# A change to a kernel

A Trainium2 kernel in raw Bass. Each change is traced through the code before it is run; then its result is given, and at the end why.

## The inputs

From the reference program:

~~~python
kernel_name = 'mk_metaformer_d2_conv_nhwc768_r2_d189d4'
~~~

The reference program's inputs, by name, type and shape:

~~~text
x: float32 [1, 32, 32, 384]
L0_conv_qkv_w: float32 [384, 1152]
L0_conv_qkv_b: float32 [1152]
L0_conv_proj_w: float32 [384, 384]
L0_conv_proj_b: float32 [384]
L0_conv_rel_pos_h: float32 [63, 32]
L0_conv_rel_pos_w: float32 [63, 32]
L0_ffn_Wr: float32 [384, 8]
L0_ffn_br: float32 [8]
L0_ffn_Wgu: float32 [8, 384, 768]
L0_ffn_bgu: float32 [8, 768]
L0_ffn_Wd: float32 [8, 384, 384]
L0_ffn_bd: float32 [8, 384]
L1_conv_w_qkv: float32 [640, 384]
L1_conv_w_out: float32 [384, 384]
L1_ffn_Wg_s: float32 [1, 384, 768]
L1_ffn_Wu_s: float32 [1, 384, 768]
L1_ffn_Wd_s: float32 [1, 768, 384]
L1_ffn_Wg_r: float32 [8, 384, 768]
L1_ffn_Wu_r: float32 [8, 384, 768]
L1_ffn_Wd_r: float32 [8, 768, 384]
L1_ffn_W_router: float32 [384, 8]
L1_ffn_expert_bias: float32 [8]
~~~

## The kernel

This version passes the check below. Parts that the changes do not touch are left out, as marked.

~~~python
from contextlib import ExitStack
import concourse.bass as bass
from concourse import mybir
F32 = mybir.dt.float32
F32R = mybir.dt.float32r
I32 = mybir.dt.int32
U32 = mybir.dt.uint32
ACT = mybir.ActivationFunctionType
ALU = mybir.AluOpType
AX = mybir.AxisListType
P = 128
GRID = 32
T = GRID * GRID
NT = T // P
C = 384
KC = C // P
D = 32
G = P // D
QK_SCALE = D ** -0.5
REL_SCALE = D ** 0.5
BANK = 512
HALF = T // BANK
WIN = 7
MASKED = -float(2 ** 100)
E = 8
TOP = 2
ALPHA, LIMIT = 1.702, 7.0
ROUTED_BLOCKS = (TOP * T + E * (P - 1)) // P
REL = 2 * GRID - 1
class Steps:
    def __init__(self, eng, sem):
        self.eng, self.sem, self.n, self.off = eng, sem, 0, None
    def value(self):
        return self.n if self.off is None else self.off + self.n
    def wait(self, ins):
        self.n += 1
        ins.then_inc(self.sem, 1)
        self.eng.wait_ge(self.sem, self.value())
    def enter(self, turn, per_turn):
        self.first, self.per = self.n, per_turn
        self.off = turn * per_turn
    def leave(self, turns):
        assert self.n - self.first == self.per
        self.off = None
        self.n = self.first + self.per * turns
class Moe:
    def __init__(self, layer, inner, shared):
        self.layer, self.I, self.shared = layer, inner, shared
        self.IC = inner // P
        self.ordinals = E + shared
        self.first_routed = NT * shared
        self.blocks = self.first_routed + ROUTED_BLOCKS
        self.loads = 2 if shared else 4
        self.blocks_before = 0
        self.loads_before = 0
def build(nc, x, qkv_w, qk_b, v_b, proj_w, proj_b, rel_both, Wr0, br0, Wgu0, bgu0, Wd0, bd0,
# ... lines 57 to 60 left out
    def sb(name, shape, dt=F32):
        size = 2 if dt == mybir.dt.bfloat16 else 4
        for n in shape[1:]:
            size *= n
        t = nc.alloc_sbuf_tensor_at(name, shape, dt, offset=base[0])
        base[0] += size + (-size) % 64
        top[0] = max(top[0], base[0])
        return t
# ... lines 69 to 71 left out
    with ctx:
        def sem(name):
            return ctx.enter_context(nc.semaphore(name))
        X = sb("X", [P, NT, C])
# ... lines 76 to 79 left out
        XnT = sb("XnT", [P, KC, T])
        ident = sb("ident", [P, P])
        before = sb("before", [P, P])
# ... lines 83 to 106 left out
        place = sb("place", [P, NT, E])
# ... lines 108 to 118 left out
        v_bias = sb("v_bias", [P, C])
        p_bias = sb("p_bias", [P, C])
        relh_bd = sb("relh_bd", [P, REL, G])
        relw_bd = sb("relw_bd", [P, REL, G])
        rel_t = sb("rel_t", [P, 2, REL])
        V = sb("V", [P, NT, C])
# ... lines 125 to 128 left out
        QA = sb("QA", [P, 2, G, T], F32R)
        KA = sb("KA", [P, 2, G, T], F32R)
        QKB = sb("QKB", [P, 2, 2, G, T], F32R)
        assert base[0] <= nc.sbuf_usable_end, base[0]
        part = {}
        for n, name in enumerate(("q_hi", "q_lo", "k_hi", "k_lo", "rh_hi", "rh_lo", "rw_hi", "rw_lo")):
            part[name] = nc.alloc_sbuf_tensor_at(f"part_{name}", [P, KC, T], F32R, offset=parts_base + n * 4 * KC * T)
        spare = parts_base + 4 * (2 * 2 * G * T + 2 * G * T)
        q32 = nc.alloc_sbuf_tensor_at("q32", [P, KC, T], F32, offset=spare)
        key_const = nc.alloc_sbuf_tensor_at("key_const", [P, T], F32, offset=spare + 4 * KC * T)
        Wqkv = nc.alloc_sbuf_tensor_at("Wqkv", [P, KC, 3 * C], F32, offset=spare + 4 * G * T)
# ... lines 140 to 163 left out
        PS = ctx.enter_context(nc.psum_tensor("PS", [P, 8, BANK], F32))
        xs = nc.dram_tensor("block_rows_in", [(NT + ROUTED_BLOCKS) * P, C], F32, kind="Internal").ap()
        ys = nc.dram_tensor("block_rows_out", [(NT + ROUTED_BLOCKS) * P, C], F32, kind="Internal").ap()
        key_rows = nc.dram_tensor("key_rows", [P, T], F32, kind="Internal").ap()
        zero_rows = nc.dram_tensor("zero_rows", [2 * D, T], F32, kind="Internal").ap()
        mask_rows = nc.dram_tensor("mask_rows", [P, T], F32, kind="Internal").ap()
        part_rows = {name: nc.dram_tensor(f"rows_{name}", [KC, P, T], F32, kind="Internal").ap() for name in part}
        x_in = sem("x_in")
        const_in = sem("const_in")
        pool_const = sem("pool_const")
        rel_in = sem("rel_in")
        rel_ready = sem("rel_ready")
        const_stored = sem("const_stored")
# ... lines 177 to 185 left out
        job_psum = sem("job_psum")
        job_act = sem("job_act")
        job_dve = sem("job_dve")
        hi_act = sem("hi_act")
        q_split = sem("q_split")
        parts_stored = sem("parts_stored")
        a_in = [sem("a_in0"), sem("a_in1")]
        b_in = [sem("b_in0"), sem("b_in1")]
        max_psum = sem("max_psum")
        max_done = sem("max_done")
        nmax_psum = sem("nmax_psum")
        nmax_act = sem("nmax_act")
# ... lines 198 to 228 left out
        added = sem("added")
        out_done = sem("out_done")
        block = ctx.enter_context(nc.Block())
        A_DMAS = [[28, 28, 24], [24, 12, 8]]
        B_DMAS = [[20, 20, 16], [16, 8, 4]]
        def placed(dmas, layer, c):
            return 16 * sum(dmas[la][ch] for la in range(2) for ch in range(KC)
                            if (la, ch) <= (layer, c) and ch % 2 == c % 2)
        HI_JOBS = 16 + KC * HALF
        JOBS = [2 * KC * HALF + NT + 16, (KC + 1) * HALF + NT]
        def jobs(layer):
            q = [("q", c, h) for c in range(KC) for h in range(HALF)]
            k = [("k", c, h) for c in range(KC if layer == 0 else 1) for h in range(HALF)]
            v = [("v", t, 0) for t in range(NT)]
            rel = [("relh", n, 0) for n in range(8)] + [("relw", n, 0) for n in range(8)]
            every = q + (rel if layer == 0 else []) + k + v
            assert len(every) == JOBS[layer]
            return every
        def by_act(kind):
            return kind == "q"
        def units(layer):
            out = []
            for half in range(HALF):
                for kt in range(NT):
                    lo, hi = (0, NT - 1) if layer == 0 else (kt - 1, kt + 1)
                    lo, hi = max(lo, 4 * half), min(hi, 4 * half + 3)
                    if lo <= hi:
                        out.append((half, kt, (lo - 4 * half) * P, (hi + 1 - 4 * half) * P))
            return out
        def rel_views(kind, half, a, bank):
            src = PS[:, bank, 0:4 * KC * GRID].rearrange("p (r c n) -> p c r n", r=4, c=KC)
            if kind == "relh":
                return part[f"rh_{half}"][:, :, a * P:(a + 1) * P].rearrange("p c (r n) -> p c r n", r=4), src
            return part[f"rw_{half}"][:, :, :].rearrange("p c (n r) -> p c r n", r=GRID)[:, :, 4 * a:4 * a + 4, :], src
        U = [len(units(0)), len(units(1))]
        PV_BEFORE = [0, KC * U[0]]
        TILES = G * NT
        def keys_of(layer, qt):
            return (0, T) if layer == 0 else (max(qt - 1, 0) * P, min(qt + 2, NT) * P)
        def tiles_at(layer, u):
            return range(TILES * u // U[layer], TILES * (u + 1) // U[layer])
        for layer in range(2):
            assert tiles_at(layer, U[layer] // 2)[0] == TILES // 2
        def evacuated(eng, layer, n):
            done = jobs(0) if layer else []
            mine = done + jobs(layer)[:n + 1]
            kind = jobs(layer)[n][0]
            count = sum(by_act(j[0]) == by_act(kind) for j in mine)
            eng.wait_ge(job_act if by_act(kind) else job_dve, count)
        def flat(bank, banks):
            return PS[:, bank:bank + banks, :].rearrange("p b n -> p (b n)")
        @block.sync
        def _(sp):
            x_view = x.rearrange("(t p) c -> p t c", p=P)
            for t in range(NT):
                sp.dma_start(X[:, t, :], x_view[:, t, :]).then_inc(x_in, 16)
            sp.dma_start(router_w[:, 0], Wr0.rearrange("(k p) e -> p k e", p=P)).then_inc(const_in, 16)
            sp.dma_start(router_w[:, 1], Wr1.rearrange("(k p) e -> p k e", p=P)).then_inc(const_in, 16)
            sp.dma_start(router_b[:, 0], br0.partition_broadcast(P)).then_inc(const_in, 16)
            sp.dma_start(router_b[:, 1], br1.partition_broadcast(P)).then_inc(const_in, 16)
            for layer in range(2):
                if layer == 0:
                    sp.dma_start(Wqkv[:, :, :], qkv_w.rearrange("(k p) n -> p k n", p=P)).then_inc(wqkv_in[0], 16)
                    sp.dma_start(qk_bias[:, :], qk_b).then_inc(wqkv_in[0], 16)
                    sp.dma_start(v_bias[:, :], v_b.partition_broadcast(P)).then_inc(wqkv_in[0], 16)
                    sp.dma_start(p_bias[:, :], proj_b.partition_broadcast(P)).then_inc(wqkv_in[0], 16)
                    sp.dma_start(Wproj[:, :, :], proj_w.rearrange("(k p) n -> p k n", p=P)).then_inc(wqkv_in[0], 16)
# ... lines 296 to 302 left out
                if layer == 0:
                    sp.wait_ge(pool_const, 2)
                    sp.dma_start(key_rows[D:P, :], key_const[D:P, :]).then_inc(const_stored, 16)
                    sp.dma_start(mask_rows[D:3 * D, :], mask_const[D:3 * D, :]).then_inc(const_stored, 16)
                    for n in range(2):
                        sp.dma_start(zero_rows[D * n:D * n + D, :], mask_const[0:D, :]).then_inc(const_stored, 16)
                    sp.wait_ge(const_stored, 16 * 4)
                chunks = {"q": KC, "rh": KC, "rw": KC, "k": KC if layer == 0 else 1}
                sp.wait_ge(q_split, KC * (layer + 1))
                kinds = [j[0] for j in jobs(layer)]
                for name, kind in (("q", None), ("rh", "relh"), ("rw", "relw"), ("k", "k")):
                    if kind and kind not in kinds:
                        continue
                    if kind:
                        evacuated(sp, layer, len(kinds) - 1 - kinds[::-1].index(kind))
                    n = chunks[name]
                    for half in ("hi", "lo"):
                        sp.dma_start(part_rows[f"{name}_{half}"][0:n].rearrange("c p t -> p c t"),
                                     part[f"{name}_{half}"][:, 0:n, :].bitcast(F32)).then_inc(parts_stored, 16)
                sp.wait_ge(parts_stored, 16 * (8 if layer == 0 else 12))
                def place(dst, src, done):
                    sp.dma_start(dst.bitcast(F32), src).then_inc(done, 16)
                def head(name, c, g):
                    rows = slice(D * g, D * g + D) if name[0] in "qk" else slice(g, P, G)
                    return part_rows[name][c, rows, :]
                def place_a(c):
                    s, done, n = c % 2, a_in[c % 2], 0
                    for g in range(G):
                        todo = [(QA[0:D, s, g, :], head("q_hi", c, g)), (QA[3 * D:P, s, g, :], head("q_lo", c, g))]
                        if layer == 0:
                            todo += [(QA[D:2 * D, s, g, :], head("rh_hi", c, g)), (QA[2 * D:3 * D, s, g, :], head("rw_hi", c, g))]
                        elif c < 2:
                            todo += [(QA[D:3 * D, s, g, :], mask_rows[D:3 * D, :])]
                        if layer == 0 or c == 0:
                            todo += [(KA[0:D, s, g, :], head("k_hi", c, g)), (KA[3 * D:P, s, g, :], head("k_hi", c, g))]
                            if c < 2:
                                todo += [(KA[D:3 * D, s, g, :], key_rows[D:3 * D, :])]
                        for dst, src in todo:
                            place(dst, src, done)
                        n += len(todo)
                    assert n == A_DMAS[layer][c], n
                def place_b(c):
                    s, done, n = c % 2, b_in[c % 2], 0
                    for g in range(G):
                        todo = [(QKB[0:D, s, 0, g, :], head("q_hi", c, g))]
                        if layer == 0:
                            todo += [(QKB[D:2 * D, s, 0, g, :], head("rh_lo", c, g)), (QKB[2 * D:3 * D, s, 0, g, :], head("rw_lo", c, g))]
                        if layer == 0 or c == 0:
                            todo += [(QKB[0:D, s, 1, g, :], head("k_lo", c, g))]
                            if c < 2:
                                todo += [(QKB[D:P, s, 1, g, :], key_rows[D:P, :])]
                        if layer == 1 and c < 2:
                            todo += [(QKB[D:3 * D, s, 0, g, :], zero_rows)]
                        for dst, src in todo:
                            place(dst, src, done)
                        n += len(todo)
                    assert n == B_DMAS[layer][c], n
                place_a(0)
                place_b(0)
                place_a(1)
                sp.wait_ge(job_psum, JOBS[0] if layer == 0 else JOBS[0] + JOBS[1])
                place_b(1)
                sp.wait_ge(pv_done, PV_BEFORE[layer] + U[layer])
                place_a(2)
# ... lines 367 to 380 left out
                def load(b):
                    sp.dma_start(xb[:, b % 2, :], xs[bass.ds(b * P, P), :]).then_inc(xb_in[b % 2], 16)
                def load_waiting(b, par):
                    sp.wait_ge(bT_psum, m.blocks_before + b - 1)
                    sp.dma_start(xb[:, par, :], xs[bass.ds(b * P, P), :]).then_inc(xb_in[par], 16)
                def store(b, par):
                    sp.wait_ge(y_dve, m.blocks_before + b + 1)
                    sp.dma_start(ys[bass.ds(b * P, P), :], yb[:, par, :]).then_inc(y_stored[par], 16)
# ... lines 389 to 394 left out
                def step(b, par, more=True):
                    if more:
                        load_waiting(b + 2, par)
                    store(b, par)
                def steps(lo, hi):
                    for b in range(lo, hi):
                        step(b, b % 2, b + 2 < m.blocks)
# ... lines 402 to 421 left out
        @block.gpsimd
        def _(pool):
            st = Steps(pool, pool_step)
            st.wait(pool.memset(relh_bd[:, :, :], 0.0))
            st.wait(pool.memset(relw_bd[:, :, :], 0.0))
            st.wait(pool.memset(ident[:, :], 0.0))
            st.wait(pool.affine_select(out=ident[:, :], in_=ident[:, :], compare_op=ALU.not_equal, fill=1.0,
                                       base=0, pattern=[[-1, P]], channel_multiplier=1))
            st.wait(pool.memset(ones[:, :], 1.0))
            st.wait(pool.affine_select(out=before[:, :], in_=ones[:, :], compare_op=ALU.is_gt, fill=0.0,
                                       base=0, pattern=[[1, P]], channel_multiplier=-1))
            st.wait(pool.iota(iota_e[:, :], pattern=[[1, E]], base=0, channel_multiplier=0,
# ... lines 434 to 457 left out
                                               base=start + WIN - 1 - (GRID - 1), pattern=pat(slope),
                                               channel_multiplier=1))
            pool.sem_inc(pool_const, 1)
            pool.wait_ge(rel_in, 16 * G)
            for g in range(G):
                rows = slice(D * g, D * g + D)
                st.wait(pool.tensor_scalar(relh_bd[rows, :, g], rel_t[rows, 0, :], REL_SCALE, None, ALU.mult))
                st.wait(pool.tensor_scalar(relw_bd[rows, :, g], rel_t[rows, 1, :], REL_SCALE, None, ALU.mult))
            pool.sem_inc(rel_ready, 1)
            for layer in range(2):
                if stop_after <= 2 * layer + 1:
                    break
# ... lines 470 to 473 left out
                def load_weights(gate_up, down, slot):
                    for n, src in enumerate(gate_up):
                        width = 2 * m.I // len(gate_up)
                        pool.dma_start(Wgu[layer][:, slot, :, n * width:(n + 1) * width],
                                       src.rearrange("(k p) n -> p k n", p=P)).then_inc(w_in, 16)
                    pool.dma_start(Wd[layer][:, slot], down.rearrange("(k p) n -> p k n", p=P)).then_inc(w_in, 16)
                WIN_LOAD = 16 * (3 if m.shared else 4)
                w_before = 0 if layer == 0 else 16 * 4 * E
                def expert(e, slot):
                    if m.shared:
                        load_weights([Wg_r[bass.ds(e, 1)].rearrange("a k n -> (a k) n"),
                                      Wu_r[bass.ds(e, 1)].rearrange("a k n -> (a k) n")],
                                     Wd_r[bass.ds(e, 1)].rearrange("a k n -> (a k) n"), slot)
                    else:
                        load_weights([Wgu0[bass.ds(e, 1)].rearrange("a k n -> (a k) n")],
                                     Wd0[bass.ds(e, 1)].rearrange("a k n -> (a k) n"), slot)
                        pool.dma_start(bgu[0][:, slot, :], bgu0[bass.ds(e, 1)].rearrange("a n -> (a n)").partition_broadcast(P)).then_inc(w_in, 16)
                        pool.dma_start(bd[0][:, slot, :], bd0[bass.ds(e, 1)].rearrange("a n -> (a n)").partition_broadcast(P)).then_inc(w_in, 16)
# ... lines 492 to 525 left out
        def _(act):
            def ln_and_transposes(n):
                act.wait_ge(var_ready, n + 1)
                act.activation(std[:, :], var_eps[:, :], ACT.Sqrt).then_inc(std_ready, 1)
                for j in range(0, 6, 2):
                    act.wait_ge(xT_psum, 6 * n + j + 1)
                    act.activation(XnT[:, j // 2, (j % 2) * BANK:(j % 2 + 1) * BANK], PS[:, j, :],
                                   ACT.Copy).then_inc(xT_act, 1)
            for layer in range(2):
                ln_and_transposes(2 * layer)
                act.wait_ge(wqkv_in[layer], 16 * (5 if layer == 0 else 2))
                for n, (kind, a, b) in enumerate(jobs(layer)):
                    if kind == "v":
                        continue
                    act.wait_ge(job_psum, JOBS[0] * layer + n + 1)
                    bank = n % 8
                    cols = slice(b * BANK, (b + 1) * BANK)
                    if kind == "q":
                        if layer == 0:
                            act.activation(q32[:, a, cols], PS[:, bank, :], ACT.Identity, bias=qk_bias[:, a:a + 1]).then_inc(job_act, 1)
                        else:
                            act.activation(q32[:, a, cols], PS[:, bank, :], ACT.Copy).then_inc(job_act, 1)
                        continue
                    if kind == "k":
# ... lines 550 to 558 left out
                def chunk_exps(c, first):
                    n = c + KC * layer
                    act.wait_ge(nmax_psum, n + 1)
                    for g in range(G):
                        last = act.activation(QKB[3 * D:P, bass.ds(c % 2, 1), 0, g, :].rearrange("p a n -> p (a n)"),
                                              PS[D * g:D * g + D, 4:6, :].rearrange("p b n -> p (b n)"), ACT.Copy)
                    last.then_inc(nmax_act, 1)
                    def unit_exps(unit, par, lo, hi, skip):
                        for pair in range(2):
                            done = c * (2 * U[layer]) + unit * 2 + (2 * base + pair + 1)
                            act.wait_ge(score_psum, done)
                            if pair == 0 and not skip:
                                act.wait_ge(pv_done, c * U[layer] + unit + (base - 1))
                            act.activation(expS[:, 2 * par + pair, :].rearrange("p (b n) -> p b n", b=2)[:, :, lo:hi],
                                           PS[:, 2 * pair:2 * pair + 2, lo:hi], ACT.Exp, scale=QK_SCALE).then_inc(exp_done, 1)
                    if layer == 0:
                        if first:
                            unit_exps(0, 0, 0, BANK, True)
                            unit_exps(1, 1, 0, BANK, True)
                        with act.Fori(1 if first else 0, U[0] // 2) as i:
                            unit_exps(i * 2, 0, 0, BANK, False)
                            unit_exps(i * 2 + 1, 1, 0, BANK, False)
                    else:
                        for unit, (half, kt, lo, hi) in enumerate(units(1)):
                            unit_exps(unit, unit % 2, lo, hi, False)
                if layer == 0:
                    chunk_exps(0, True)
                with act.Fori(1 if layer == 0 else 0, KC) as c:
                    chunk_exps(c, False)
# ... lines 588 to 594 left out
                def copy_xT(b, par):
                    act.wait_ge(bT_psum, b + (o + 1))
                    if not (isinstance(b, int) and b < 2):
                        act.wait_ge(gu_psum, b + (o - 1))
                    act.activation(xbT[:, par].rearrange("p k n -> p (k n)"), PS[:, 6, 0:C], ACT.Copy).then_inc(bT_act, 1)
# ... lines 600 to 610 left out
                def copy_hT(b, par):
                    act.wait_ge(hT_psum, b + (o + 1))
                    if not (isinstance(b, int) and b < 2):
                        act.wait_ge(y_psum, b + (o - 1))
                    act.activation(hidT[:, par, 0:3].rearrange("p k n -> p (k n)"),
                                   PS[:, 3 * par, 0:3 * P], ACT.Copy).then_inc(hT_copied, 1)
                def step(b, par, more):
                    copy_hT(b, par)
                    if more >= 2:
                        copy_xT(b + 2, par)
                    if more >= 1:
                        gate(b + 1, 1 - par)
# ... lines 623 to 635 left out
        def _(dve):
            st = Steps(dve, dve_step)
            def layernorm(n, eps):
                if n == 0:
                    dve.wait_ge(x_in, 16 * NT)
                for t in range(NT):
                    last = dve.bn_stats(stats[:, t, :], X[:, t, :])
                st.wait(last)
                for t in range(NT):
                    last = dve.bn_aggr(mv[:, t, :], stats[:, t, :])
                st.wait(last)
                dve.tensor_scalar(var_eps[:, :], mv[:, :, 1], eps, None, ALU.add).then_inc(var_ready, 1)
                dve.wait_ge(std_ready, n + 1)
                st.wait(dve.reciprocal(rstd[:, :], std[:, :]))
                for t in range(NT):
                    dve.tensor_scalar(Xn[:, t, :], X[:, t, :], mv[:, t, 0:1], rstd[:, t:t + 1],
                                      ALU.subtract, ALU.mult).then_inc(xn_ready, 1)
                for j in range(1, 6, 2):
                    dve.wait_ge(xT_psum, 6 * n + j + 1)
                    dve.tensor_copy(XnT[:, j // 2, (j % 2) * BANK:(j % 2 + 1) * BANK], PS[:, j, :]).then_inc(xT_dve, 1)
            for layer in range(2):
# ... lines 657 to 663 left out
                for n, (kind, a, b) in enumerate(jobs(layer)):
                    bank = n % 8
                    cols = slice(b * BANK, (b + 1) * BANK)
                    if kind == "q":
                        if b == HALF - 1:
                            dve.wait_ge(job_act, HALF * (KC * layer + a + 1))
                            st.wait(dve.tensor_copy(part["q_hi"][:, a, :], q32[:, a, :]))
                            dve.tensor_tensor(part["q_lo"][:, a, :], q32[:, a, :], part["q_hi"][:, a, :].bitcast(F32),
                                              ALU.subtract).then_inc(q_split, 1)
                        continue
                    if kind == "v":
                        dve.wait_ge(job_psum, JOBS[0] * layer + n + 1)
                        if layer == 0:
                            dve.tensor_tensor(V[:, a, :], PS[:, bank, 0:C], v_bias[:, :], ALU.add).then_inc(job_dve, 1)
                        else:
                            dve.tensor_copy(V[:, a, 0:P], PS[:, bank, 0:P]).then_inc(job_dve, 1)
                        continue
                    rounded += 1
                    dve.wait_ge(hi_act, HI_JOBS * layer + rounded)
                    if kind == "k":
                        bias = qk_bias[:, KC + a:KC + a + 1] if layer == 0 else 0.0
                        dve.scalar_tensor_tensor(part["k_lo"][:, a, cols], PS[:, bank, :], bias,
                                                 part["k_hi"][:, a, cols].bitcast(F32), ALU.add,
                                                 ALU.subtract).then_inc(job_dve, 1)
                    else:
                        dst, src = rel_views(kind, "lo", a, bank)
                        hi, _ = rel_views(kind, "hi", a, bank)
                        dve.tensor_tensor(dst, src, hi.bitcast(F32), ALU.subtract).then_inc(job_dve, 1)
                def maxima(c, part):
                    with dve.Fori(0, TILES // 2 // NT) as i:
                        for qt in range(NT):
                            t = i * NT + (part * TILES // 2 + qt)
                            dve.wait_ge(max_psum, t + (TILES * (KC * layer + c) + 1))
                            lo, hi = keys_of(layer, qt)
                            if c == 0:
                                pair = (i * NT + (part * TILES // 2 + qt)) % 3
                                src = PS[:, bass.ds(pair * 2, 2), :] if layer == 0 else PS[:, bass.ds(pair * 2, 1), 0:hi - lo]
                            else:
                                src = PS[:, 4:6, :] if layer == 0 else PS[:, 4 + qt % 2, 0:hi - lo]
                            dve.tensor_reduce(nmax[:, c, bass.ds(t, 1)], src, axis=AX.X if layer and c else AX.XY,
                                              op=ALU.max, negate=True).then_inc(max_done, 1)
                maxima(0, 0)
                maxima(0, 1)
                for c in range(KC):
                    for half in range(HALF):
                        if c + 1 < KC:
                            maxima(c + 1, half)
                        dve.wait_ge(pv_done, PV_BEFORE[layer] + U[layer] * c + U[layer] // 2 * (half + 1))
                        st.wait(dve.reciprocal(recip[:, :], PS[:, 7, :]))
                        dve.tensor_tensor(attT[:, c, half * BANK:(half + 1) * BANK], PS[:, 6, :], recip[:, :],
# ... lines 714 to 785 left out
                def copy_hT(b, par):
                    if not m.shared:
                        return
                    dve.wait_ge(hT_psum, b + (o + 1))
                    if not (isinstance(b, int) and b < 2):
                        dve.wait_ge(y_psum, b + (o - 1))
                    dve.tensor_copy(hidT[:, par, 3:6].rearrange("p k n -> p (k n)"),
                                    PS[:, 3 * par + 1, 0:3 * P]).then_inc(hT_copied, 1)
                def hidden(b, par):
                    I = m.I
# ... lines 796 to 828 left out
                def stored_before(b, par):
                    before = 0 if layer == 0 else 16 * ((moes[0].blocks + 1 - par) // 2)
                    if isinstance(b, int):
                        return before + 8 * (b - par)
                    return b * 8 + (before - 8 * par)
                def step(b, par, more):
                    copy_hT(b, par)
                    if more >= 1:
                        hidden(b + 1, 1 - par)
                    copy_y(b, par)
# ... lines 839 to 851 left out
                for t in range(NT):
# ... lines 853 to 858 left out
                    dve.scalar_tensor_tensor(X[:, t, :], got[:, t % 2, 1, :], weight[:, 1, t:t + 1], X[:, t, :],
                                             ALU.mult, ALU.add).then_inc(added, 1)
                dve.wait_ge(added, NT * (layer + 1))
                if stop_after == 2 * layer + 2:
                    return
        @block.tensor
        def _(pe):
            pe.wait_ge(pool_const, 2)
            def transposes(n):
                for j in range(6):
                    kc, half = j // 2, j % 2
                    for t in range(4 * half, 4 * half + 4):
                        pe.wait_ge(xn_ready, NT * n + t + 1)
                        last = pe.transpose(PS[:, j, (t % 4) * P:(t % 4 + 1) * P], Xn[:, t, kc * P:(kc + 1) * P], ident[:, :])
                    last.then_inc(xT_psum, 1)
                pe.wait_ge(xT_act, 3 * (n + 1))
                pe.wait_ge(xT_dve, 3 * (n + 1))
            for layer in range(2):
# ... lines 877 to 879 left out
                for n, (kind, a, b) in enumerate(jobs(layer)):
# ... lines 881 to 885 left out
                        for kc in range(KC):
                            last = pe.matmul(PS[:, bank, :], Wqkv[:, kc, col:col + P], XnT[:, kc, b * BANK:(b + 1) * BANK],
                                             start=kc == 0, stop=kc == KC - 1)
                    elif kind == "v":
                        for kc in range(KC):
                            last = pe.matmul(PS[:, bank, 0:v_width], XnT[:, kc, a * P:(a + 1) * P],
                                             Wqkv[:, kc, v_col:v_col + v_width], start=kc == 0, stop=kc == KC - 1)
                    else:
                        if a == 0 and kind == "relh":
                            evacuated(pe, layer, HALF * KC - 1)
                            pe.wait_ge(rel_ready, 1)
                        table = relh_bd if kind == "relh" else relw_bd
                        for r in range(4):
# ... lines 899 to 901 left out
                            last = pe.matmul(PS[:, bank, r * KC * GRID:(r + 1) * KC * GRID].rearrange("p (c n) -> p c n", c=KC),
                                             table[:, i:i + GRID, :].rearrange("p j g -> p (j g)"), rhs, start=r == 0, stop=r == 3, skip_group_check=True)
                    last.then_inc(job_psum, 1)
                njobs = len(jobs(layer))
                for n in range(njobs - 8, njobs):
                    evacuated(pe, layer, n)
                def max_tile(c, t):
                    g, qt = t // NT, t % NT
                    number = TILES * (KC * layer + c) + t
                    lo, hi = keys_of(layer, qt)
                    if c == 0:
                        bank = 2 * (t % 3)
                        if t >= 3:
                            pe.wait_ge(max_done, number - 2)
                    else:
                        bank = 4 if layer == 0 else 4 + qt % 2
                        pe.wait_ge(max_done, number if layer == 0 or t == 0 else number - 1)
                    for k0 in range(lo, hi, BANK):
                        k1 = min(k0 + BANK, hi)
                        last = pe.matmul(PS[:, bank + (k0 - lo) // BANK, 0:k1 - k0], QA[:, c % 2, g, qt * P:(qt + 1) * P],
                                         KA[:, c % 2 if layer == 0 else 0, g, k0:k1], start=True, stop=True)
                    last.then_inc(max_psum, 1)
                def maxima_rows(c):
                    pe.wait_ge(max_done, TILES * (KC * layer + c + 1))
                    for qt in range(NT):
                        for g in range(G):
                            col = NT * g + qt
                            last = pe.matmul(PS[D * g:D * g + D, 4 + qt // 4, (qt % 4) * P:(qt % 4 + 1) * P],
                                             nmax[:, c, col:col + 1].broadcast_to([P, D]), ident[:, :],
                                             start=qt % 4 == 0, stop=qt % 4 == 3, skip_group_check=True)
                    last.then_inc(nmax_psum, 1)
                    pe.wait_ge(nmax_act, KC * layer + c + 1)
# ... lines 934 to 959 left out
                        last = pe.matmul(PS[D * g:D * g + D, 7, lo:hi], ones[:, 0:D], probs[g],
                                         start=first, stop=last_one, skip_group_check=True)
                    last.then_inc(pv_done, 1)
                pe.wait_ge(a_in[0], placed(A_DMAS, layer, 0))
                for t in range(TILES):
                    max_tile(0, t)
                for c in range(KC):
                    maxima_rows(c)
                    pe.wait_ge(b_in[c % 2], placed(B_DMAS, layer, c))
                    scores(c, 0, 0)
                    scores(c, 0, 1)
                    for u in range(U[layer]):
                        tiles = list(tiles_at(layer, u)) if c + 1 < KC else []
                        if c + 1 < KC and u == 0:
                            pe.wait_ge(a_in[(c + 1) % 2], placed(A_DMAS, layer, c + 1))
                        more = u + 1 < U[layer]
                        for n, t in enumerate(tiles[:2]):
# ... lines 977 to 1010 left out
                WIN_LOAD = 16 * (3 if m.shared else 4)
                w_before = 0 if layer == 0 else 64 * E
                xb_before = 16 * o
                def transpose_x(b, par):
                    pe.wait_ge(xb_in[par], b * 8 + (16 + 16 * ((o + 1 - par) // 2) - 8 * par))
                    if not (isinstance(b, int) and b == 0):
                        pe.wait_ge(bT_act, b + o)
                    for kc in range(KC):
                        last = pe.transpose(PS[:, 6, kc * P:(kc + 1) * P], xb[:, par, kc * P:(kc + 1) * P], ident[:, :])
                    last.then_inc(bT_psum, 1)
# ... lines 1021 to 1033 left out
                def transpose_h(b, par):
                    pe.wait_ge(hid_done, b + (o + 1))
                    for i in range(m.IC):
                        last = pe.transpose(PS[:, 3 * par + i // 3, (i % 3) * P:(i % 3 + 1) * P],
                                            hid[:, par, i * P:(i + 1) * P], ident[:, :])
                    last.then_inc(hT_psum, 1)
# ... lines 1040 to 1050 left out
                def step(b, par, more):
                    if more >= 1:
                        gate_up(b + 1, 1 - par)
                    transpose_h(b, par)
                    if more >= 2:
                        transpose_x(b + 2, par)
                    down(b, par)
# ... lines 1058 to 1069 left out
_OUT = ((1, 32, 32, 384), "float32")
def kernel(**inputs):
# ... lines 1072 to 1091 left out
    args = {k: nc.dram_tensor(f"in_{k}", v.shape, mybir.dt.from_np(v.dtype), kind="ExternalInput").ap()
            for k, v in arrays.items()}
    out = nc.dram_tensor("out_0", (T, C), mybir.dt.from_np(np.dtype(_OUT[1])), kind="ExternalOutput").ap()
# ... lines 1095 to 1098 left out
~~~

## The check

Each version is built for the chip and then run in the instruction-level simulator with its race detector on. The run must end, and the outputs must be finite and agree with the reference within bounds. A version can fail by a data race, a semaphore race, a deadlock, NaN or inf, wrong values, a read of memory that it has not written, or a refusal by the build. The simulator fills memory that was never written with NaN and refuses most reads of bytes that still belong to an earlier tile. The race detector takes semaphore waits and drains, with what follows from them, as order. Queue order serves between TensorE's matmuls and transposes, except in the row-tile case below; on another engine it does not order a compute instruction's write after an earlier compute instruction's read, whatever the distance. It also counts as data races, when nothing orders them, two engines on one PSUM bank and 32-partition quadrant, reads included; two matmuls from different row tiles of one tiling mode into one bank and quadrant; and two Pool instructions in which different Q7 cores both read or both write the same 16 partitions, the cores being counted from each operand's start partition. A wait on an engine's compute instruction covers its earlier compute instructions. Most reads of SBUF or PSUM bytes last written under another tensor's name are refused, padding included.

## Change 1, to the kernel above

~~~diff
--- before.py
+++ after.py
@@ -131,7 +131,7 @@
         QKB = sb("QKB", [P, 2, 2, G, T], F32R)
         assert base[0] <= nc.sbuf_usable_end, base[0]
         part = {}
-        for n, name in enumerate(("q_hi", "q_lo", "k_hi", "k_lo", "rh_hi", "rh_lo", "rw_hi", "rw_lo")):
+        for n, name in enumerate(("q_hi", "q_lo", "rh_hi", "rh_lo", "rw_hi", "rw_lo", "k_hi", "k_lo")):
             part[name] = nc.alloc_sbuf_tensor_at(f"part_{name}", [P, KC, T], F32R, offset=parts_base + n * 4 * KC * T)
         spare = parts_base + 4 * (2 * 2 * G * T + 2 * G * T)
         q32 = nc.alloc_sbuf_tensor_at("q32", [P, KC, T], F32, offset=spare)
@@ -168,8 +168,9 @@
         zero_rows = nc.dram_tensor("zero_rows", [2 * D, T], F32, kind="Internal").ap()
         mask_rows = nc.dram_tensor("mask_rows", [P, T], F32, kind="Internal").ap()
         part_rows = {name: nc.dram_tensor(f"rows_{name}", [KC, P, T], F32, kind="Internal").ap() for name in part}
-        x_in = sem("x_in")
+        x_in = [sem(f"x_in{n}") for n in range(4)]
         const_in = sem("const_in")
+        ident_ready = sem("ident_ready")
         pool_const = sem("pool_const")
         rel_in = sem("rel_in")
         rel_ready = sem("rel_ready")
@@ -191,6 +192,8 @@
         parts_stored = sem("parts_stored")
         a_in = [sem("a_in0"), sem("a_in1")]
         b_in = [sem("b_in0"), sem("b_in1")]
+        v_psum = sem("v_psum")
+        v_done = sem("v_done")
         max_psum = sem("max_psum")
         max_done = sem("max_done")
         nmax_psum = sem("nmax_psum")
@@ -229,19 +232,18 @@
         added = sem("added")
         out_done = sem("out_done")
         block = ctx.enter_context(nc.Block())
-        A_DMAS = [[28, 28, 24], [24, 12, 8]]
-        B_DMAS = [[20, 20, 16], [16, 8, 4]]
+        A_DMAS = [[7, 7, 6], [6, 3, 2]]
+        B_DMAS = [[5, 5, 4], [4, 2, 1]]
         def placed(dmas, layer, c):
             return 16 * sum(dmas[la][ch] for la in range(2) for ch in range(KC)
                             if (la, ch) <= (layer, c) and ch % 2 == c % 2)
         HI_JOBS = 16 + KC * HALF
-        JOBS = [2 * KC * HALF + NT + 16, (KC + 1) * HALF + NT]
+        JOBS = [2 * KC * HALF + 16, (KC + 1) * HALF]
         def jobs(layer):
             q = [("q", c, h) for c in range(KC) for h in range(HALF)]
             k = [("k", c, h) for c in range(KC if layer == 0 else 1) for h in range(HALF)]
-            v = [("v", t, 0) for t in range(NT)]
             rel = [("relh", n, 0) for n in range(8)] + [("relw", n, 0) for n in range(8)]
-            every = q + (rel if layer == 0 else []) + k + v
+            every = q + k[:HALF] + (rel if layer == 0 else []) + k[HALF:]
             assert len(every) == JOBS[layer]
             return every
         def by_act(kind):
@@ -280,8 +282,8 @@
         @block.sync
         def _(sp):
             x_view = x.rearrange("(t p) c -> p t c", p=P)
-            for t in range(NT):
-                sp.dma_start(X[:, t, :], x_view[:, t, :]).then_inc(x_in, 16)
+            for n in range(4):
+                sp.dma_start(X[:, 2 * n:2 * n + 2, :], x_view[:, 2 * n:2 * n + 2, :]).then_inc(x_in[n], 16)
             sp.dma_start(router_w[:, 0], Wr0.rearrange("(k p) e -> p k e", p=P)).then_inc(const_in, 16)
             sp.dma_start(router_w[:, 1], Wr1.rearrange("(k p) e -> p k e", p=P)).then_inc(const_in, 16)
             sp.dma_start(router_b[:, 0], br0.partition_broadcast(P)).then_inc(const_in, 16)
@@ -307,60 +309,66 @@
                     for n in range(2):
                         sp.dma_start(zero_rows[D * n:D * n + D, :], mask_const[0:D, :]).then_inc(const_stored, 16)
                     sp.wait_ge(const_stored, 16 * 4)
-                chunks = {"q": KC, "rh": KC, "rw": KC, "k": KC if layer == 0 else 1}
+                def store(name, lo, hi):
+                    for half in ("hi", "lo"):
+                        sp.dma_start(part_rows[f"{name}_{half}"][lo:hi].rearrange("c p t -> p c t"),
+                                     part[f"{name}_{half}"][:, lo:hi, :].bitcast(F32)).then_inc(parts_stored, 16)
+                def last_job(kind, a):
+                    evacuated(sp, layer, max(n for n, j in enumerate(jobs(layer)) if j[0] == kind and j[1] <= a))
                 sp.wait_ge(q_split, KC * (layer + 1))
-                kinds = [j[0] for j in jobs(layer)]
-                for name, kind in (("q", None), ("rh", "relh"), ("rw", "relw"), ("k", "k")):
-                    if kind and kind not in kinds:
-                        continue
-                    if kind:
-                        evacuated(sp, layer, len(kinds) - 1 - kinds[::-1].index(kind))
-                    n = chunks[name]
-                    for half in ("hi", "lo"):
-                        sp.dma_start(part_rows[f"{name}_{half}"][0:n].rearrange("c p t -> p c t"),
-                                     part[f"{name}_{half}"][:, 0:n, :].bitcast(F32)).then_inc(parts_stored, 16)
-                sp.wait_ge(parts_stored, 16 * (8 if layer == 0 else 12))
+                store("q", 0, KC)
+                last_job("k", 0)
+                store("k", 0, 1)
+                if layer == 0:
+                    last_job("relh", 7)
+                    store("rh", 0, KC)
+                    last_job("relw", 7)
+                    store("rw", 0, KC)
+                sp.wait_ge(parts_stored, 16 * (8 if layer == 0 else 14))
                 def place(dst, src, done):
                     sp.dma_start(dst.bitcast(F32), src).then_inc(done, 16)
-                def head(name, c, g):
-                    rows = slice(D * g, D * g + D) if name[0] in "qk" else slice(g, P, G)
-                    return part_rows[name][c, rows, :]
+                def heads(name, c):
+                    order = "(g p) t -> p g t" if name[0] in "qk" else "(p g) t -> p g t"
+                    return part_rows[name][c].rearrange(order, g=G)
+                def for_heads(rows):
+                    n = rows.shape[0]
+                    return rows.rearrange("p (a t) -> p a t", a=1).broadcast_to([n, G, T])
                 def place_a(c):
-                    s, done, n = c % 2, a_in[c % 2], 0
-                    for g in range(G):
-                        todo = [(QA[0:D, s, g, :], head("q_hi", c, g)), (QA[3 * D:P, s, g, :], head("q_lo", c, g))]
-                        if layer == 0:
-                            todo += [(QA[D:2 * D, s, g, :], head("rh_hi", c, g)), (QA[2 * D:3 * D, s, g, :], head("rw_hi", c, g))]
-                        elif c < 2:
-                            todo += [(QA[D:3 * D, s, g, :], mask_rows[D:3 * D, :])]
-                        if layer == 0 or c == 0:
-                            todo += [(KA[0:D, s, g, :], head("k_hi", c, g)), (KA[3 * D:P, s, g, :], head("k_hi", c, g))]
-                            if c < 2:
-                                todo += [(KA[D:3 * D, s, g, :], key_rows[D:3 * D, :])]
-                        for dst, src in todo:
-                            place(dst, src, done)
-                        n += len(todo)
-                    assert n == A_DMAS[layer][c], n
+                    s, done = c % 2, a_in[c % 2]
+                    todo = [(QA[0:D, s], heads("q_hi", c)), (QA[3 * D:P, s], heads("q_lo", c))]
+                    if layer == 0:
+                        todo += [(QA[D:2 * D, s], heads("rh_hi", c)), (QA[2 * D:3 * D, s], heads("rw_hi", c))]
+                    elif c < 2:
+                        todo += [(QA[D:3 * D, s], for_heads(mask_rows[D:3 * D, :]))]
+                    if layer == 0 or c == 0:
+                        todo += [(KA[0:D, s], heads("k_hi", c)), (KA[3 * D:P, s], heads("k_hi", c))]
+                        if c < 2:
+                            todo += [(KA[D:3 * D, s], for_heads(key_rows[D:3 * D, :]))]
+                    for dst, src in todo:
+                        place(dst, src, done)
+                    assert len(todo) == A_DMAS[layer][c], len(todo)
                 def place_b(c):
-                    s, done, n = c % 2, b_in[c % 2], 0
-                    for g in range(G):
-                        todo = [(QKB[0:D, s, 0, g, :], head("q_hi", c, g))]
-                        if layer == 0:
-                            todo += [(QKB[D:2 * D, s, 0, g, :], head("rh_lo", c, g)), (QKB[2 * D:3 * D, s, 0, g, :], head("rw_lo", c, g))]
-                        if layer == 0 or c == 0:
-                            todo += [(QKB[0:D, s, 1, g, :], head("k_lo", c, g))]
-                            if c < 2:
-                                todo += [(QKB[D:P, s, 1, g, :], key_rows[D:P, :])]
-                        if layer == 1 and c < 2:
-                            todo += [(QKB[D:3 * D, s, 0, g, :], zero_rows)]
-                        for dst, src in todo:
-                            place(dst, src, done)
-                        n += len(todo)
-                    assert n == B_DMAS[layer][c], n
+                    s, done = c % 2, b_in[c % 2]
+                    todo = [(QKB[0:D, s, 0], heads("q_hi", c))]
+                    if layer == 0:
+                        todo += [(QKB[D:2 * D, s, 0], heads("rh_lo", c)), (QKB[2 * D:3 * D, s, 0], heads("rw_lo", c))]
+                    elif c < 2:
+                        todo += [(QKB[D:3 * D, s, 0], for_heads(zero_rows))]
+                    if layer == 0 or c == 0:
+                        todo += [(QKB[0:D, s, 1], heads("k_lo", c))]
+                        if c < 2:
+                            todo += [(QKB[D:P, s, 1], for_heads(key_rows[D:P, :]))]
+                    for dst, src in todo:
+                        place(dst, src, done)
+                    assert len(todo) == B_DMAS[layer][c], len(todo)
                 place_a(0)
+                if layer == 0:
+                    last_job("k", KC - 1)
+                    store("k", 1, KC)
+                    sp.wait_ge(parts_stored, 16 * 10)
                 place_b(0)
                 place_a(1)
-                sp.wait_ge(job_psum, JOBS[0] if layer == 0 else JOBS[0] + JOBS[1])
+                sp.wait_ge(v_psum, NT * (layer + 1))
                 place_b(1)
                 sp.wait_ge(pv_done, PV_BEFORE[layer] + U[layer])
                 place_a(2)
@@ -422,11 +430,18 @@
         @block.gpsimd
         def _(pool):
             st = Steps(pool, pool_step)
-            st.wait(pool.memset(relh_bd[:, :, :], 0.0))
-            st.wait(pool.memset(relw_bd[:, :, :], 0.0))
             st.wait(pool.memset(ident[:, :], 0.0))
             st.wait(pool.affine_select(out=ident[:, :], in_=ident[:, :], compare_op=ALU.not_equal, fill=1.0,
                                        base=0, pattern=[[-1, P]], channel_multiplier=1))
+            pool.sem_inc(ident_ready, 1)
+            st.wait(pool.memset(relh_bd[:, :, :], 0.0))
+            st.wait(pool.memset(relw_bd[:, :, :], 0.0))
+            pool.wait_ge(rel_in, 16 * G)
+            for g in range(G):
+                rows = slice(D * g, D * g + D)
+                st.wait(pool.tensor_scalar(relh_bd[rows, :, g], rel_t[rows, 0, :], REL_SCALE, None, ALU.mult))
+                st.wait(pool.tensor_scalar(relw_bd[rows, :, g], rel_t[rows, 1, :], REL_SCALE, None, ALU.mult))
+            pool.sem_inc(rel_ready, 1)
             st.wait(pool.memset(ones[:, :], 1.0))
             st.wait(pool.affine_select(out=before[:, :], in_=ones[:, :], compare_op=ALU.is_gt, fill=0.0,
                                        base=0, pattern=[[1, P]], channel_multiplier=-1))
@@ -458,12 +473,6 @@
                                                base=start + WIN - 1 - (GRID - 1), pattern=pat(slope),
                                                channel_multiplier=1))
             pool.sem_inc(pool_const, 1)
-            pool.wait_ge(rel_in, 16 * G)
-            for g in range(G):
-                rows = slice(D * g, D * g + D)
-                st.wait(pool.tensor_scalar(relh_bd[rows, :, g], rel_t[rows, 0, :], REL_SCALE, None, ALU.mult))
-                st.wait(pool.tensor_scalar(relw_bd[rows, :, g], rel_t[rows, 1, :], REL_SCALE, None, ALU.mult))
-            pool.sem_inc(rel_ready, 1)
             for layer in range(2):
                 if stop_after <= 2 * layer + 1:
                     break
@@ -535,8 +544,6 @@
                 ln_and_transposes(2 * layer)
                 act.wait_ge(wqkv_in[layer], 16 * (5 if layer == 0 else 2))
                 for n, (kind, a, b) in enumerate(jobs(layer)):
-                    if kind == "v":
-                        continue
                     act.wait_ge(job_psum, JOBS[0] * layer + n + 1)
                     bank = n % 8
                     cols = slice(b * BANK, (b + 1) * BANK)
@@ -636,9 +643,9 @@
         def _(dve):
             st = Steps(dve, dve_step)
             def layernorm(n, eps):
-                if n == 0:
-                    dve.wait_ge(x_in, 16 * NT)
                 for t in range(NT):
+                    if n == 0 and t % 2 == 0:
+                        dve.wait_ge(x_in[t // 2], 16)
                     last = dve.bn_stats(stats[:, t, :], X[:, t, :])
                 st.wait(last)
                 for t in range(NT):
@@ -671,13 +678,6 @@
                             dve.tensor_tensor(part["q_lo"][:, a, :], q32[:, a, :], part["q_hi"][:, a, :].bitcast(F32),
                                               ALU.subtract).then_inc(q_split, 1)
                         continue
-                    if kind == "v":
-                        dve.wait_ge(job_psum, JOBS[0] * layer + n + 1)
-                        if layer == 0:
-                            dve.tensor_tensor(V[:, a, :], PS[:, bank, 0:C], v_bias[:, :], ALU.add).then_inc(job_dve, 1)
-                        else:
-                            dve.tensor_copy(V[:, a, 0:P], PS[:, bank, 0:P]).then_inc(job_dve, 1)
-                        continue
                     rounded += 1
                     dve.wait_ge(hi_act, HI_JOBS * layer + rounded)
                     if kind == "k":
@@ -689,6 +689,14 @@
                         dst, src = rel_views(kind, "lo", a, bank)
                         hi, _ = rel_views(kind, "hi", a, bank)
                         dve.tensor_tensor(dst, src, hi.bitcast(F32), ALU.subtract).then_inc(job_dve, 1)
+                def values(t, bank):
+                    dve.wait_ge(v_psum, t + (NT * layer + 1))
+                    width = C if layer == 0 else P
+                    dst = V[:, bass.ds(t, 1), 0:width].rearrange("p a n -> p (a n)")
+                    if layer == 0:
+                        dve.tensor_tensor(dst, PS[:, bank, 0:width], v_bias[:, :], ALU.add).then_inc(v_done, 1)
+                    else:
+                        dve.tensor_copy(dst, PS[:, bank, 0:width]).then_inc(v_done, 1)
                 def maxima(c, part):
                     with dve.Fori(0, TILES // 2 // NT) as i:
                         for qt in range(NT):
@@ -702,6 +710,9 @@
                                 src = PS[:, 4:6, :] if layer == 0 else PS[:, 4 + qt % 2, 0:hi - lo]
                             dve.tensor_reduce(nmax[:, c, bass.ds(t, 1)], src, axis=AX.X if layer and c else AX.XY,
                                               op=ALU.max, negate=True).then_inc(max_done, 1)
+                            if c == 0 and qt % G == 0:
+                                n = qt // G
+                                values(i * 2 + (part * HALF * 2 + n), 6 + n)
                 maxima(0, 0)
                 maxima(0, 1)
                 for c in range(KC):
@@ -863,7 +874,7 @@
                     return
         @block.tensor
         def _(pe):
-            pe.wait_ge(pool_const, 2)
+            pe.wait_ge(ident_ready, 1)
             def transposes(n):
                 for j in range(6):
                     kc, half = j // 2, j % 2
@@ -886,10 +897,6 @@
                         for kc in range(KC):
                             last = pe.matmul(PS[:, bank, :], Wqkv[:, kc, col:col + P], XnT[:, kc, b * BANK:(b + 1) * BANK],
                                              start=kc == 0, stop=kc == KC - 1)
-                    elif kind == "v":
-                        for kc in range(KC):
-                            last = pe.matmul(PS[:, bank, 0:v_width], XnT[:, kc, a * P:(a + 1) * P],
-                                             Wqkv[:, kc, v_col:v_col + v_width], start=kc == 0, stop=kc == KC - 1)
                     else:
                         if a == 0 and kind == "relh":
                             evacuated(pe, layer, HALF * KC - 1)
@@ -905,6 +912,13 @@
                 njobs = len(jobs(layer))
                 for n in range(njobs - 8, njobs):
                     evacuated(pe, layer, n)
+                def values(t):
+                    if t >= 2:
+                        pe.wait_ge(v_done, NT * layer + t - 1)
+                    for kc in range(KC):
+                        last = pe.matmul(PS[:, 6 + t % 2, 0:v_width], XnT[:, kc, t * P:(t + 1) * P],
+                                         Wqkv[:, kc, v_col:v_col + v_width], start=kc == 0, stop=kc == KC - 1)
+                    last.then_inc(v_psum, 1)
                 def max_tile(c, t):
                     g, qt = t // NT, t % NT
                     number = TILES * (KC * layer + c) + t
@@ -960,9 +974,14 @@
                         last = pe.matmul(PS[D * g:D * g + D, 7, lo:hi], ones[:, 0:D], probs[g],
                                          start=first, stop=last_one, skip_group_check=True)
                     last.then_inc(pv_done, 1)
-                pe.wait_ge(a_in[0], placed(A_DMAS, layer, 0))
                 for t in range(TILES):
+                    if t % G == 0:
+                        values(t // G)
+                    if t == 0:
+                        pe.wait_ge(a_in[0], placed(A_DMAS, layer, 0))
                     max_tile(0, t)
+                pe.wait_ge(pool_const, 2)
+                pe.wait_ge(v_done, NT * (layer + 1))
                 for c in range(KC):
                     maxima_rows(c)
                     pe.wait_ge(b_in[c % 2], placed(B_DMAS, layer, c))
~~~

### Trace

1. Hunks in order.
 - `part` tuple: k_hi/k_lo move from places 2, 3 to 6, 7.
 - Semaphores: `x_in` becomes four; `ident_ready`, `v_psum`, `v_done` are new.
 - `A_DMAS`/`B_DMAS` shrink; `JOBS` and `jobs` lose "v", and two k jobs go before rel.
 - SP: X in four loads; stores regrouped, with k chunks 1..2 after `place_a(0)`; placements become one DMA for four heads.
 - Pool: ident first, rel tables before the other constants.
 - ACT and DVE: the "v" branches go; DVE waits per X pair and gets `values` inside `maxima(0, ·)`.
 - PE: first wait is `ident_ready`; `values(t)` in banks 6/7 inside the max-tile loop; `pool_const` and `v_done` waited afterwards.

2. Job counts. Layer 0: 6 q + 2 k + 16 rel + 4 k = 28 = 2*3*2+16. Layer 1: 6+2 = 8 = (3+1)*2. `HI_JOBS` = 22 still counts k and rel. `evacuated` counts non-q jobs against `job_dve`, which no longer receives v increments; the v jobs left `jobs` too, so the two agree. Relh's `evacuated(pe, layer, HALF*KC-1)` still names job 5, the last q.

3. DMA counts. `place_a` layer 0: 2+2+2+1 = 7, 7, then 6; layer 1: 2+1+2+1 = 6, 2+1 = 3, 2. `place_b` layer 0: 1+2+1+1 = 5, 5, 4; layer 1: 4, 2, 1. All equal the tables. `parts_stored`: q 2, k0 2, rh 2, rw 2 = 8, then 10, then layer 1 reaches 14; each wait is the sum of all issued, so no partial completion can meet it.

4. Shapes. `QA[0:D, s]` is [32,4,1024]. "(g p) t" gives row 32g+p, the old slice; "(p g) t" gives row 4p+g, the old `slice(g, P, G)`. `for_heads` gives [n,1,T] broadcast to [n,4,T], a repeated source, which the Trainium skill allows for a DMA. These close.

5. V path. PE issues `values(0)` before tile 0, `values(1)` before tile 4, and so on to `values(7)` before tile 28, in bank 6+t%2. DVE: part 0, i=0, qt=0 gives t=0 in bank 6; qt=4 gives t=1 in bank 7; i=1 gives 2, 3; part 1 gives 4..7. Reuse of bank 6 by t=2 waits `v_done` ≥ 1, that is t=0 evacuated. Max tiles of c=0 use banks 0..5. Before banks 6/7 are used for PV, PE waits `v_done` ≥ 8*(layer+1), which also covers V's bytes. All eight last jobs were evacuated before `values(0)`. Can it stall? `values(2)` comes at tile 8 and needs DVE past tile 0, which it is; SP's `v_psum` ≥ 8 needs only `a_in[0]`, already issued. No cycle.
 `v_col` and `v_width` are set in lines left out.

6. Pool and constants. The affine_select of ident is waited by `st.wait` before `pool.sem_inc(ident_ready, 1)`, so the transposes are ordered. `ones` is read by PE only after `pe.wait_ge(pool_const, 2)`. The `rel_in` loads are in left-out lines. SP's printed stores need relh jobs, which need `rel_ready`; whether the loads precede SP's `pool_const` wait is not shown, so no verdict is drawn from it. X pairs: `x_in[t // 2]` ≥ 16 precedes tiles 2n and 2n+1.

7. Byte map of the parts. `parts_base` itself is set in a left-out line, but `spare = parts_base + 4*(2*2*G*T + 2*G*T)` is parts_base + 98304, which is QA (32768) + KA (32768) + QKB slot 0 (32768) if the parts start at QA. The guard of `place_b(1)` by the last reader of Wqkv, and of `place_b(0)` by the k stores, fits that. Each part is 12288 bytes. New places: q_hi 0, q_lo 12288, rh_hi 24576, rh_lo 36864, rw_hi 49152, rw_lo 61440, k_hi 73728..86016, k_lo 86016..98304. QKB slot 0 holds q at 65536..81920 and k at 81920..98304.

8. Do the placements collide with unstored parts? `place_a(0)` writes 0..16384 and 32768..49152: q and rh, stored by the wait for 8. `place_a(1)` writes 16384..32768 and 49152..65536: q_lo, rh_hi, rw, stored. `place_b(0)` writes QKB slot 0 after `sp.wait_ge(parts_stored, 16 * 10)`. `place_b(1)` is after `v_psum`; q32 and key_const have been read by then (relh jobs, `q_split`, `const_stored`). The DMA writers are ordered.

9. QKB slot 0 has another writer, though. ACT's `chunk_exps(0, True)` does `act.wait_ge(nmax_psum, n + 1)` and writes `QKB[3*D:P, bass.ds(c % 2, 1), 0, g, :]`: partitions 96..127, bytes 65536+4096g. For g=3 that is 77824..81920. k_hi chunk 1 is 73728+4096 = 77824..81920: exactly the same bytes. Who still reads them? SP's `store("k", 1, KC)`, a DMA from `part["k_hi"][:, 1:3, :]`, issued after `place_a(0)`.

10. Is that DMA complete before ACT writes? Chain back from ACT: `nmax_psum` ≥ 1 comes from `maxima_rows(0)`, which follows `max_done` ≥ 32, `v_done` ≥ 8, `pool_const` ≥ 2 and `a_in[0]` ≥ 112. The seven DMAs of `place_a(0)` were issued before the k store, so their completion says nothing about it. `parts_stored` ≥ 160 is waited by SP alone, and first passes on to `place_b(0)` and `place_a(1)`, meaning `b_in[0]` and `a_in[1]`. PE waits `b_in[0]` only after `maxima_rows(0)` has returned, and that function itself waits `nmax_act`; `a_in[1]` is waited later still, at u == 0. SP's `v_psum` wait goes the other way. DVE waits on neither. PE's own `evacuated` waits order the compute writers and readers of k_hi, not the store.
 ACT's left-out lines 550-558 stand in the k and rel branch; nothing printed there or after gives ACT a wait on `parts_stored`.

11. Was this closed before? In the old map bytes 65536..81920 held rh_lo and rw_hi, all stored under the wait for 8 DMAs that preceded `place_a(0)`, so `a_in[0]` carried the order. The new map plus the late k store removes it. The Trainium skill's DMA page leaves only the completion semaphore as an order for the DMA's read, and none of the ACT path has seen it. Chunks 0 (stored early) and 2 (81920 up, the k half) are not hit; chunk 1, partitions 96..127, is.

12. Layer 1 stores only k chunk 0, under the wait for 14 before `place_a(0)`, so it is free of this.

13. Weighing: counts, shapes, banks and V ordering close. The open item is the unordered pair in layer 0: the SP store DMA reading k_hi chunk 1 against the ACT copy of the maxima into `QKB[96:128, 0, 0, 3, :]`. With neither a wait nor a drain ordering the pair, the detector should report it whatever the timing, and it precedes any effect on values. The forecast is a data race.

Verdict before the run: it fails with a data race (chance of passing: 8 in 100).

### Result

The version failed with a data race.

~~~text
RaceCondition: Single-core race (core 0)
WRITE(QKB_108) without proper synchronization with prior op READ(part_k_hi_115) that updates parts_stored to 144, but this WRITE only waited on parts_stored >= 128. The prior op is SDMA packets on HWDGE queue of SP (qSPDynamicHW) engines 0,1,2,3,4,5,6,7,8,9,10,11,12,13,14,15 (#36 on engine 0).
Prior Instruction I-183 :  SP DMACopy wait:S[job_dve]>=22 out=[dt.float32@rows_k_hi_set+131072:[[1024, 128], [131072, 2], [1, 1024]]] in=[dt.float32@part_k_hi_115_set+1024:[[3072, 128], [1024, 2], [1, 1024]]] queue=qSPDynamicHW mode=Copy oob_is_err=True cce_op=AluOpType.bypass single_packet=False ant_dge_precooked=True  update:S[parts_stored]+=16
Current Instruction I-958 : ACT Activation out=[dt.float32r@QKB_108_set+1575936:[[16384, 32], [1, 1024]]] in=[dt.float32@PS_set+395264:[[4096, 32], [1, 1024]], 0, 1, 0] func=ActivationFunctionType.Copy  update:S[nmax_act]++1
~~~

## Trying a fix

Steps 9 to 11 found it: prior I-183 is the k_hi store, reading from part_k_hi offset +1024 (chunk 1), raising parts_stored to 144. I-958 is ACT's g=3 copy into QKB partitions 96..127, ordered only after 128. ACT must see both late stores, 160.

~~~diff
--- before.py
+++ after.py
@@ -565,4 +565,6 @@
                 base = PV_BEFORE[layer]
                 def chunk_exps(c, first):
+                    if first:
+                        act.wait_ge(parts_stored, 16 * 10)
                     n = c + KC * layer
                     act.wait_ge(nmax_psum, n + 1)
~~~

Only layer 0's first chunk_exps waits for 160, which needs all ten stores and therefore their reads complete. The stores need the evacuated k jobs and nothing from ACT's exps, so no cycle arises. Layer 1's increments follow SP's own wait for 160, so they cannot race with the new wait. Other overlapping bytes are ordered by the wait for 128 and a_in. A fault beyond I-958, in left-out lines or layer 1, remains possible. Chance of passing: 84 in 100.

The patched version passed the check.

The run confirms that ACT's wait for 160 cures the reported race and deadlocks nowhere; the patched version was not run on a chip. Both late stores raise `parts_stored`, so only the full count shows that the k_hi store has completed. What it gives up: ACT's first maxima copy can no longer overlap the k_lo store, whose chunks 1 and 2 it does not touch. The late store and the new tuple order stay.

## Why change 1 failed

The rule comes from the Trainium skill's DMA page: only the completion semaphore shows that a DMA has finished, so a compute engine that later writes its source needs an order that reaches its reads. Such an order can come from the store's own semaphore, directly or through others, or from a wait, directly or through others, for the full count of a later DMA with a packet behind the store's in the same ring on each engine that the store uses, since when that packet completes the earlier packet has finished reading. ACT had neither. Before the change, SP's wait for all eight stores ahead of `place_a(0)` gave ACT that order.

On a chip nothing holds ACT back either; a late store would put maxima into `rows_k_hi` for chunk 1, head 3. How often is not run.

The trace in hindsight. The forecast of a data race was right. Steps 9 and 10 decided it and hold. The recounted values hold too: 28 and 8 jobs, 7/7/6 and 5/5/4 DMAs, `parts_stored` 8, 10, 14, bytes 77824..81920, old rh_lo and rw_hi at 61440..86016. Step 11 goes too far where it leaves only the completion semaphore as an order for a DMA's read: within one ring a later packet's write also comes after it. That does not help here, since the DMAs behind `a_in[0]` were issued before the store. Step 7 rested on the unseen `parts_base`, and step 10 on ACT's left-out lines; the message settles both for this pair. The placing of the `rel_in` loads in step 6 is not the fault reported, and the patched version leaves it unchanged and passes.

To carry over. When a store is moved behind a later DMA and its source aliases another buffer, list every writer of those bytes, compute engines included, and check that each one is ordered after the store's reads. The completion of a DMA issued before the store does not give that order.
